# A change to a kernel

A Trainium2 kernel in Tile. Each change is traced through the code before it is run; then its result is given, and at the end why.

## The inputs

From the reference program:

~~~python
kernel_name = 'mk_seq_preln_d2_jaxref_r8_b7c2e4'
~~~

The reference program's inputs, by name, type and shape:

~~~text
L0_attn_x: float32 [8, 1024, 128]
L0_attn_Wq: float32 [256, 128]
L0_attn_Wkv_down: float32 [64, 128]
L0_attn_Wk_up: float32 [256, 64]
L0_attn_Wv_up: float32 [256, 64]
L0_attn_Wo: float32 [128, 256]
L0_ffn_gate_w: float32 [14, 128]
L0_ffn_w1: float32 [14, 128, 256]
L0_ffn_b1: float32 [14, 256]
L0_ffn_w2: float32 [14, 256, 128]
L0_ffn_b2: float32 [14, 128]
L1_attn_Wq: float32 [128, 128]
L1_attn_Wk: float32 [128, 128]
L1_attn_Wv: float32 [128, 128]
L1_attn_Wo: float32 [128, 128]
L1_ffn_router_w: float32 [8, 128]
L1_ffn_W1: float32 [8, 128, 512]
L1_ffn_b1: float32 [8, 512]
L1_ffn_W2: float32 [8, 512, 128]
L1_ffn_b2: float32 [8, 128]
~~~

## The kernel

This version passes the check below. Parts that the changes do not touch are left out, as marked.

~~~python
from contextlib import ExitStack
from types import SimpleNamespace
import concourse.bass as bass
import concourse.tile as tile
from concourse import mybir
from concourse._compat import with_exitstack
F32 = mybir.dt.float32
BF16 = mybir.dt.bfloat16
U32 = mybir.dt.uint32
AF = mybir.ActivationFunctionType
ALU = mybir.AluOpType
AX = mybir.AxisListType
# ... lines 13 to 16 left out
D = 128
# ... lines 18 to 67 left out
):
# ... lines 69 to 132 left out
    def looked_up(table, nt, engine, top):
        held = {}
        def value(j):
            if j not in held:
                n = min(6, nt - j)
                _, values = nc.values_load_multi_w_load_instructions(
                    table[0:1, j:j + n], engines=[engine], min_val=0, max_val=top,
# ... lines 140 to 142 left out
            return held.pop(j)
# ... lines 144 to 157 left out
    with ExitStack() as ph:
        wts = ph.enter_context(tc.tile_pool(name="a_w", bufs=1))
# ... lines 160 to 165 left out
            engines={mybir.EngineType.PE, mybir.EngineType.DVE, mybir.EngineType.Activation}
        ))
        def pinned(f, *args, **kw):
            return tc.keep_in_program_order(f(*args, **kw))
        wkd_sb = wts.tile([R0, D], F32, name="wkd_sb")
        nc.scalar.dma_start(out=wkd_sb, in_=wkd)
        wku_sb = wts.tile([R0, 2 * P], F32, name="wku_sb")
        nc.scalar.dma_start(out=wku_sb, in_=wku)
        wq_sb = wts.tile([P, 2 * P], F32, name="wq_sb")
        nc.scalar.dma_start(out=wq_sb, in_=wq)
        wvu_sb = wts.tile([R0, 8 * HD0], F32, name="wvu_sb")
        nc.scalar.dma_start(out=wvu_sb, in_=wvu)
        wo0_sb = wts.tile([P, 2, D], F32, name="wo0_sb")
        nc.scalar.dma_start(out=wo0_sb, in_=wo0.rearrange("(g p) d -> p g d", p=P))
        gate_sb = wts.tile([P, E0], F32, name="gate_sb")
        nc.scalar.dma_start(out=gate_sb, in_=gate)
        ones_h = wts.tile([P, P], BF16, name="ones_h")
        nc.gpsimd.memset(ones_h, 1.0)
        wk_sb, wv_sb = (wts.tile([D, 8 * HD0], F32, name=name) for name in ("wk_sb", "wv_sb"))
        def load_rest():
            for b in range(1, NB):
                pinned(nc.sync.dma_start, out=xs[b], in_=x[b].rearrange("(c p) d -> p c d", p=P))
            pinned(nc.sync.dma_start, out=blob, in_=blob0)
            nil = work.tile([P, TI0 * D], F32, name="nil", tag="nums", bufs=1)
            pinned(nc.gpsimd.memset, nil, 0.0)
            pinned(
                nc.gpsimd.dma_start,
                out=rows_in[:E0 * REG0, :].rearrange("(e r) d -> e r d", e=E0)[:, :TW0, :].rearrange(
                    "e (p i) d -> p e (i d)", i=TI0
                ),
                in_=nil.unsqueeze(1).to_broadcast([P, E0, TI0 * D]),
            )
            pinned(
                nc.gpsimd.dma_start,
                out=rows_in[E0 * REG0:, :].rearrange("(p i) d -> p (i d)", i=TI0), in_=nil,
            )
        vs, outs = {}, {}
        qTs, kTs, nmps, nbs = {}, {}, {}, {}
        def bank(shape=(P, BLK), name="big"):
            return big.tile(list(shape), F32, name=name, tag="big")
        class Norm:
            def __init__(self, b, c0, n, xn, xt):
                self.b, self.c0, self.n, self.xn, self.xt = b, c0, n, xn, xt
                self.off = stat0.tile([P, n], F32, name=f"off{n}", bufs=3)
                self.st = stat0.tile([P, n, 6], F32, name=f"bnst{n}", bufs=2)
            def stats(self, i, n=2):
                for j in range(i, i + n):
                    nc.vector.bn_stats(self.st[:, j, :], xs[self.b][:, self.c0 + j, :])
                for j in range(i, i + n):
                    nc.vector.bn_aggr(mvs[self.b][:, self.c0 + j, :], self.st[:, j, :])
            def power(self):
                cs = slice(self.c0, self.c0 + self.n)
                ve = stat0.tile([P, self.n], F32, name=f"ve{self.n}")
                nc.vector.tensor_scalar(ve, mvs[self.b][:, cs, 1], LN_EPS, None, ALU.add)
                pinned(nc.gpsimd.tensor_tensor, rstds[self.b][:, cs], ve, mhalf[:, :self.n], ALU.pow)
            def offset(self):
                cs = slice(self.c0, self.c0 + self.n)
                nc.vector.scalar_tensor_tensor(
                    self.off, mvs[self.b][:, cs, 0], -1.0, rstds[self.b][:, cs], ALU.mult, ALU.mult
                )
            def scaled(self, i, shared=False):
                for j in (i, i + 1):
                    c = self.c0 + j
                    if shared and j % 2:
                        nc.vector.tensor_scalar(
                            self.xn[:, c, :], xs[self.b][:, c, :], mvs[self.b][:, c, 0:1],
                            rstds[self.b][:, c:c + 1], ALU.subtract, ALU.mult,
                        )
                        continue
                    nc.scalar.activation(
                        self.xn[:, c, :], xs[self.b][:, c, :], AF.Identity, bias=self.off[:, j:j + 1],
                        scale=rstds[self.b][:, c:c + 1],
                    )
            def turned(self, i, n=CPK):
                tp = bank((P, n, P), "tp")
                for j in range(n):
                    nc.tensor.transpose(tp[:, j, :], self.xn[:, self.c0 + i + j, :], ident)
                c = self.c0 + i
                nc.scalar.copy(self.xt[:, c * P:(c + n) * P], tp.rearrange("p c t -> p (c t)"))
        def combined_weights():
# ... lines 246 to 253 stand in the diff
                vs[b] = work.tile([P, CPB, 8 * HD0], F32, name="v")
            for i in range(2):
                c = 2 * c2 + i
                nc.tensor.matmul(
                    ps[:, i, :], lhsT=xT[b][:, c * P:(c + 1) * P], rhs=wv_sb, start=True, stop=True
                )
            nc.scalar.copy(vs[b][:, 2 * c2:2 * c2 + 2, :], ps)
        def project(n, of_k, h):
            b, g = divmod(n, 2)
            if n not in kTs:
                qTs[n] = work.tile([P, T], F32, name="qT", bufs=3)
                kTs[n] = work.tile([P, T], F32, name="kT", bufs=3)
            dst, w = (kTs, wk_sb) if of_k else (qTs, wq_sb)
            cols = slice(h * BLK, (h + 1) * BLK)
            ps = bank(name="prj")
            nc.tensor.matmul(ps, lhsT=w[:, g * P:(g + 1) * P], rhs=xT[b][:, cols], start=True, stop=True)
            nc.scalar.copy(dst[n][:, cols], ps)
        def largest(n, qc, kb, hp, pools=(big, big)):
            if n not in nmps:
                nmps[n] = stat0.tile([P, 4, CPB, 2], F32, name="nmp")
                nbs[n] = work.tile([P, T], BF16, name="nb")
            for h, pool in zip((2 * hp, 2 * hp + 1), pools):
                r = slice(32 * h, 32 * h + 32)
                ps = pool.tile([P, BLK], F32, name="big" if pool is big else "st")
                nc.tensor.matmul(
                    ps, lhsT=qTs[n][r, qc * P:(qc + 1) * P], rhs=kTs[n][r, kb * BLK:(kb + 1) * BLK],
                    start=True, stop=True,
                )
                nc.vector.tensor_reduce(nmps[n][:, h, qc, kb:kb + 1], ps, AX.X, ALU.max, negate=True)
        spreading = []
        def spread(n, qb):
            nm = stat0.tile([P, 4, CPK], F32, name="nm")
            spreading.append((n, qb, nm))
            nc.vector.tensor_reduce(nm, nmps[n][:, :, qb * CPK:(qb + 1) * CPK, :], AX.X, ALU.min)
        def spread_rows():
            n, qb, nm = spreading.pop(0)
            ps = bank(name="nmt")
            nc.tensor.transpose(ps[:4 * CPK, :P], nm.rearrange("p h c -> p (h c)"), ident)
            parts = [stat0.tile([4 * CPK, P], BF16, name=f"part{i}") for i in range(3)]
            rest = stat0.tile([4 * CPK, P], F32, name="rest_m")
            nc.vector.tensor_copy(parts[0], ps[:4 * CPK, :P])
            nc.vector.tensor_tensor(rest, ps[:4 * CPK, :P], parts[0], ALU.subtract)
            nc.vector.tensor_copy(parts[1], rest)
            nc.vector.tensor_tensor(parts[2], rest, parts[1], ALU.subtract)
# ... lines 298 to 304 stand in the diff
        def scores(n, qb, kc, heads, e):
            cols = slice(qb * BLK, (qb + 1) * BLK)
            for h, pool in heads:
                r = slice(32 * h, 32 * h + 32)
                r3 = slice(32 * h, 32 * h + 3)
                st = pool.tile([P, BLK], F32, name="st" if pool is sc else "big")
                nc.tensor.matmul(st, lhsT=ones_h[r3, :], rhs=nbs[n][r3, cols], start=True, stop=False)
                nc.tensor.matmul(
                    st, lhsT=kTs[n][r, kc * P:(kc + 1) * P], rhs=qTs[n][r, cols], start=False, stop=True
                )
                nc.scalar.activation(e[:, h, :], st, AF.Exp, scale=SCALE0)
        vds, tops = {}, []
        def weigh(n, qb, kc, e, den, half=None):
            b, g = divmod(n, 2)
            key = (n, qb, den)
            if kc == (1 if den else 0):
                vds[key] = pvd.tile([P, BLK], F32, name="den" if den else "num")
            cols = slice(0, BLK) if half is None else slice(half * BLK // 2, (half + 1) * BLK // 2)
            for h in range(4):
                c0 = (4 * g + h) * HD0
                nc.tensor.matmul(
                    vds[key][32 * h:32 * h + 32, cols],
                    lhsT=ones[:, :HD0] if den else vs[b][:, kc, c0:c0 + HD0], rhs=e[:, h, cols],
                    start=kc == (1 if den else 0), stop=kc == CPB - 1 and half != 0,
                )
        def settle(n, qb, pieces):
            b, g = divmod(n, 2)
            if (b, 0) not in outs:
                outs[b, 0] = work.tile([P, 2, T], F32, name="outT", bufs=1)
            out_b, top = outs[b, 0], tops.pop(0)
            s = work.tile([P, BLK], F32, name="dens", bufs=1)
            nc.scalar.copy(s, vds.pop((n, qb, True)))
            w = BLK // pieces
            def divide(i):
                cols = slice(i * w, (i + 1) * w)
                nc.vector.reciprocal(s[:, cols], s[:, cols])
                pinned(
                    nc.gpsimd.tensor_tensor,
                    out_b[:, g, qb * BLK + i * w:qb * BLK + (i + 1) * w], top[:, cols], s[:, cols], ALU.mult,
                )
            return [lambda i=i: divide(i) for i in range(pieces)]
        def numerator(n, qb):
            s = work.tile([P, BLK], F32, name="nums", bufs=1)
            nc.scalar.copy(s, vds.pop((n, qb, False)))
            tops.append(s)
        moving = []
        restart = wts.tile([P, E0, CPB + 1], F32, name="restart")
        nc.gpsimd.memset(restart, 1.0)
        nc.gpsimd.memset(restart[:, :, 0], 0.0)
        class Finish:
            def __init__(self, b, c0, n):
                self.b, self.c0, self.n = b, c0, n
                self.shape = [P, n, E0]
                self.flat = "p c e -> p (c e)"
            def project(self, i, n=CPK):
                b, c0 = self.b, self.c0 + i
                ps = bank((P, n, D), "op")
                for j in range(n):
                    c = c0 + j
                    for g in range(2):
                        nc.tensor.matmul(
                            ps[:, j, :], lhsT=outs[b, 0][:, g, c * P:(c + 1) * P], rhs=wo0_sb[:, g, :],
                            start=g == 0, stop=g == 1,
                        )
                xv = xs[b][:, c0:c0 + n, :]
                nc.vector.tensor_tensor(xv, ps, xv, ALU.add)
            def norm(self):
                b = self.b
                if (b, 1) not in outs:
                    outs[b, 1] = work.tile([P, CPB, D], F32, name="xn2", bufs=2)
                    xT[b] = work.tile([P, T], F32, name="xT")
                self.xn = outs[b, 1]
                return Norm(b, self.c0, self.n, self.xn, xT[b])
            def tile(self, name, shape=None, **kw):
                return stat0.tile([P, CPB, *(shape or self.shape)[2:]], F32, name=name, **kw)[:, :self.n]
            def logits(self):
                lg = bank(self.shape, "lg")
                for j in range(self.n):
                    c = self.c0 + j
                    nc.tensor.matmul(
# ... lines 385 to 413 left out
            def third(self):
                cand = self.tile("cand")
                nc.vector.tensor_tensor(
                    cand, self.rest, self.top2.unsqueeze(2).to_broadcast(self.shape), ALU.is_lt
                )
                nc.vector.tensor_tensor(cand, cand, self.indices(), ALU.max)
                self.cand = cand
            def fourth(self):
                self.oh2 = self.choose(1, self.cand)
            def exponential2(self):
                self.e2 = self.tile("e2", [P, self.n])
                nc.scalar.activation(self.e2, self.top2, AF.Exp)
            def softmax(self):
                self.p1, self.p2 = (self.tile(name, [P, self.n]) for name in ("p1", "p2"))
                nc.vector.tensor_reduce(self.p1, self.ex, AX.X, ALU.add)
                nc.vector.reciprocal(self.p1, self.p1)
                nc.vector.tensor_tensor(self.p2, self.e2, self.p1, ALU.mult)
            def weights(self):
                s = self.tile("s12", [P, self.n])
                nc.vector.tensor_tensor(s, self.p1, self.p2, ALU.add)
                nc.vector.tensor_scalar(s, s, 1e-10, None, ALU.max)
                nc.vector.reciprocal(s, s)
                for k, p in enumerate((self.p1, self.p2)):
                    nc.vector.tensor_tensor(shares[:, k, self.b, self.c0:self.c0 + self.n], p, s, ALU.mult)
            def count(self):
                n = self.n
                both, ahead = (
                    stat0.tile([P, E0, CPB + 1], F32, name=name, bufs=1) for name in ("both", "ahead")
                )
                if n < CPB:
                    nc.vector.memset(both, 0.0)
                nc.vector.tensor_copy(both[:, :, 0], counts)
                nc.vector.tensor_tensor(
                    both[:, :, 1:n + 1].rearrange("p e c -> p c e"), self.oh1, self.oh2, ALU.add
                )
                flat = "p e c -> p (e c)"
                nc.vector.tensor_tensor_scan(
                    ahead.rearrange(flat), restart.rearrange(flat), both.rearrange(flat), 0.0, ALU.mult, ALU.add
                )
                nc.vector.tensor_copy(counts, ahead[:, :, CPB])
                self.both, self.ahead = both[:, :, 1:n + 1], ahead[:, :, :n]
            def rank(self):
                ps = bank([P, E0, self.n], "rk")
                nc.tensor.matmul(
                    ps.rearrange("p e c -> p (e c)"), lhsT=below, rhs=self.both, start=True, stop=False
                )
                nc.tensor.matmul(
                    ps.rearrange("p e c -> p (e c)"), lhsT=ones, rhs=self.ahead, start=False, stop=True
                )
                self.picks = []
                for oh in (self.oh1, self.oh2):
                    pick = self.tile("cand")
                    nc.vector.tensor_tensor(pick, ps.rearrange("p e c -> p c e"), oh, ALU.mult)
                    self.picks.append(pick)
            def places(self):
                n, b, c0 = self.n, self.b, self.c0
                ats = [stat0.tile([P, CPB], U32, name=f"at{k}") for k in range(2)]
                for k in range(2):
                    mine = ranks[:, k, b, c0:c0 + n]
                    nc.vector.tensor_reduce(mine, self.picks[k], AX.X, ALU.add)
                    to = self.tile("to", [P, n])
                    nc.vector.scalar_tensor_tensor(
                        to, chosen[:, k, b, c0:c0 + n], float(UNIT * REG0), mine, ALU.mult, ALU.add
                    )
                    nc.vector.tensor_scalar(ats[k][:, :n], to, float(TW0), None, ALU.add)
                xn = self.xn
                def move(j, k):
                    ins = nc.gpsimd.indirect_dma_start(
                        out=rows_in, out_offset=bass.IndirectOffsetOnAxis(ap=ats[k][:, j:j + 1], axis=0),
                        in_=xn[:, c0 + j, :], in_offset=None,
                    )
                    tc.declare_no_dep(ins.ins, group="rows_in", reason="rows are distinct")
                    tc.add_to_no_dep_group("rows_in", ins.ins)
                    tc.keep_in_program_order(ins)
                moving.extend(lambda j=j, k=k: move(j, k) for k in range(2) for j in range(n))
            def choice(self):
                return [
                    self.logits, self.first, self.exponentials, self.second, self.third, self.fourth,
                    self.exponential2, self.count, self.rank, self.places, self.softmax, self.weights,
                ]
# ... lines 494 to 499 stand in the diff
            n, qb = blocks[j // HALVES]
            i = j % HALVES
            largest(n, qb * CPK + i // 4, (i // 2) % 2, 1 - i % 2, **kw)
# ... lines 503 to 509 stand in the diff
        for f in norms:
            f.offset()
# ... lines 512 to 524 stand in the diff
            elif j == HALVES + 1:
                spread_rows()
            if j >= 4 and j % 2 == 0 and beside:
                beside.pop(0)()
        todo = {h: [] for h in range(STEPS)}
        for h, piece in enumerate(beside):
            todo[h].append(piece)
        def at(h, f, *args):
            todo[h].append(lambda: f(*args))
        def normalised(h0, norm, stats, power, offset, scaled, turned):
            for i, h in enumerate(stats):
                at(h0 + h, lambda i=i: norm[0].stats(2 * i))
            at(h0 + power, lambda: norm[0].power())
            at(h0 + offset, lambda: norm[0].offset())
            for i, h in enumerate(scaled):
                at(h0 + h, lambda i=i: norm[0].scaled(2 * i))
            for i, h in enumerate(turned):
                at(h0 + h, lambda i=i: norm[0].turned(CPK * i))
        def start_norm(b, norms):
            xn = work.tile([P, CPB, D], F32, name="xn", bufs=1)
            xT[b] = work.tile([P, T], F32, name="xT")
            norms.append(Norm(b, 0, CPB, xn, xT[b]))
        def prepare(b):
            h0, norm = 64 * (b - 1), []
            at(h0, start_norm, b, norm)
            normalised(h0, norm, (0, 2, 4, 6), 6, 10, (11, 12, 13, 14), (13, 16))
            for (of_k, i), h in zip(((True, 0), (False, 0), (True, 1), (False, 1)), (20, 21, 24, 25)):
                at(h0 + h, project, 2 * b, of_k, i)
            for i, h in enumerate((32, 33, 36, 37)):
                at(h0 + h, values, b, i)
            h1 = h0 + (64 if b < NB - 1 else 48)
            for (of_k, i), h in zip(((True, 0), (False, 0), (True, 1), (False, 1)), (0, 1, 4, 5)):
                at(h1 + h, project, 2 * b + 1, of_k, i)
        def complete(b):
            h0, f, norm = 64 * (b + 1), Finish(b, 0, CPB), []
            at(h0 + 8, f.project, 0)
            at(h0 + 17, f.project, CPK)
            at(h0 + 10, lambda: norm.append(f.norm()))
            normalised(h0, norm, (12, 14, 20, 22), 22, 26, (27, 28, 29, 30), (29, 32))
            hs = (36, 38, 37, 42, 46, 50, 47, 54, 56, 58, 62, 66)
            if b == NB - 2:
                hs = (33, 34, 34, 38, 39, 40, 40, 41, 42, 43, 44, 45)
            for h, piece in zip(hs, f.choice()):
                at(h0 + h, piece)
        def last_half():
            h0, f, norm = 64 * (NB - 1), Finish(NB - 1, 0, CPK), []
            at(h0 + 46, f.project, 0)
            at(h0 + 46, lambda: norm.append(f.norm()))
            normalised(h0, norm, (47, 47), 47, 48, (48, 49), (50,))
            for h, piece in zip((51, 52, 53, 53, 54, 55, 55, 56, 57, 58, 59, 60), f.choice()):
                at(h0 + h, piece)
        for b in range(NB):
            if b:
                complete(b - 1)
            if b + 1 < NB:
# ... lines 580 to 585 stand in the diff
                for hp in range(2):
                    quiet = h + LEAD >= STEPS
                    if hp == 0:
                        e = work.tile([P, 4, BLK], F32, name="e", bufs=4)
# ... lines 590 to 595 stand in the diff
                        if weighing is not None:
                            weigh(*weighing, den=False, half=hp)
                            if hp == 1 and weighing[2] == CPB - 1:
                                numerator(*weighing[:2])
                    elif hp == 0:
                        weigh(*weighing, den=False)
                    elif summing is not None:
                        weigh(*summing, den=True)
                        if summing[2] == CPB - 1:
                            dividing = settle(*summing[:2], pieces=8)
                            dividing.pop(0)()
                    for _ in range(2 if quiet else h % 2):
                        if dividing:
                            dividing.pop(0)()
                    if kc % 2 == 1 and hp == 1:
                        for i in range(4):
                            if not quiet:
                                pinned(nc.gpsimd.tensor_tensor, first[:, i, :], first[:, i, :], e[:, i, :], ALU.add)
                            elif h < STEPS - 1:
                                nc.vector.tensor_tensor(first[:, i, :], first[:, i, :], e[:, i, :], ALU.add)
                    if hp == 1:
                        weighing = (n, qb, kc, e)
                        if kc % 2 == 0:
                            first = e
                        else:
                            summing = (n, qb, kc, first)
                    if moving and (quiet or h % 4 == 2):
                        moving.pop(0)()
                    if not quiet and h % HALVES == (HALVES - 1 - LEAD) % HALVES:
                        spread(*blocks[(h + LEAD) // HALVES])
                    if spreading and h % HALVES == (HALVES + 1 - LEAD) % HALVES:
                        spread_rows()
                    for piece in todo.pop(h):
                        piece()
                    h += 1
        n, qb = blocks[-1]
        weigh(n, qb, CPB - 2, first, den=True)
        weigh(*weighing, den=True)
        weigh(*weighing, den=False)
        f = Finish(NB - 1, CPK, CPK)
        norm = f.norm()
        s = work.tile([P, BLK], F32, name="dens", bufs=1)
        num, den = (vds.pop((n, qb, d)) for d in (False, True))
        for i in range(CPK + 1):
            if i < CPK:
                cols = slice(i * P, (i + 1) * P)
                nc.vector.reciprocal(s[:, cols], den[:, cols])
                nc.vector.tensor_tensor(
                    outs[NB - 1, 0][:, n % 2, qb * BLK + i * P:qb * BLK + (i + 1) * P], num[:, cols], s[:, cols],
                    ALU.mult,
                )
            if i:
                f.project(i - 1, 1)
                norm.stats(i - 1, 1)
        norm.power()
        norm.offset()
        for i in range(0, CPK, 2):
            norm.scaled(i, shared=True)
        norm.turned(0)
        for piece in f.choice():
            piece()
        for piece in moving:
            piece()
    wts1 = ctx.enter_context(tc.tile_pool(name="c_w", bufs=1, side="right"))
    wq1_sb = wts1.tile([P, D], F32, name="wq1_sb")
    wkv_sb = wts1.tile([P, 2 * D], F32, name="wkv1_sb")
    wo_sb = wts1.tile([P, 2, D], F32, name="wo1_sb")
    router_sb = wts1.tile([P, E1], F32, name="router_sb")
    low = wts1.tile([SUB, 2, SUB], BF16, name="low")
    later = wts1.tile([SUB, SUB], BF16, name="later")
    no_state = wts1.tile([P, H1 * VW], F32, name="no_state")
    restart1 = wts1.tile([P, E1, CPB + 1], F32, name="restart1")
    vas = [wts1.tile([P, PAIR * H1, 2, 16], F32, name=f"va{i}") for i in range(4)]
    nil1 = wts1.tile([P, TI0, RW1], F32, name="nil1")
    counts1 = keep.tile([P, E1], F32, name="counts1")
    rows1 = dram.tile([ROWS1, RW1], F32, name="rows1")
    def load_layer1():
        nc.sync.dma_start(out=wq1_sb, in_=wq1)
        nc.sync.dma_start(out=wkv_sb, in_=wkv1)
        nc.sync.dma_start(out=wo_sb, in_=wo1)
# ... lines 676 to 702 left out
    with ExitStack() as ph:
# ... lines 704 to 723 left out
        def turn(t):
# ... lines 725 to 728 left out
            nc.scalar.copy(xt, ps.rearrange("p i t -> p (i t)"))
# ... lines 730 to 740 left out
            ps = py_ps.tile([P, TI0, D], F32, name="py")
# ... lines 742 to 769 left out
                    to = work.tile([P, half], F32, name="to", bufs=1)
# ... lines 771 to 779 left out
        ):
# ... lines 781 to 783 left out
            t = ahead.pop(0)
            ready = [(t, turn(t))]
            for j in range(NT0):
# ... lines 787 to 790 left out
                if ahead:
                    t = ahead.pop(0)
                    ready.append((t, turn(t)))
                (t, xt), w = ready.pop(0), weights.pop(0)
                made.append((j, t, w, hidden0(w, xt)))
                if len(made) > 1:
                    output0(*made.pop(0))
# ... lines 798 to 806 left out
            output0(*made.pop(0))
# ... lines 808 to 813 left out
    with ExitStack() as ph:
# ... lines 815 to 853 left out
        def normalise(dst, p):
            off, rs = norms.pop(p)
# ... lines 856 to 867 left out
        def behind_within(ins):
            if products:
                behind(ins, products.pop(), mybir.DependencyClass.Sync)
# ... lines 871 to 902 left out
        def transposed(dst, src):
# ... lines 904 to 906 left out
            nc.scalar.copy(dst, tp.rearrange("p c t -> p (c t)"))
# ... lines 908 to 910 left out
        def front_transposed(p):
            xTs[p] = xt = work.tile([P, TP], F32, name="xTp", bufs=3)
            transposed(xt, xns.pop(p))
        def front_project(p):
            qks[p] = qk = work.tile([P, 2, TP], F32, name="qk", bufs=4)
            ps = pm.tile([P, 2, TP], F32, name="qk_ps", tag="pm")
            for i, w in enumerate((wq1_sb, wkv_sb[:, :D])):
# ... lines 918 to 922 left out
        def keys_values(p):
            ps = pm.tile([P, 2, PAIR, D], F32, name="kv_ps", tag="pm")
            xt = xTs.pop(p)
# ... lines 926 to 932 left out
            for s in range(2):
                r = slice(SUB * s, SUB * s + SUB)
                nc.scalar.copy(
                    vas[p % 4][r, :, s, :HD1], ps[r, 0].rearrange("p c (h m) -> p (c h) m", h=H1)
                )
            nc.scalar.copy(kk, ps[:, 1])
# ... lines 939 to 983 left out
        def within(p):
            oT = pm.tile([P, PAIR, 2, 2, SUB], F32, name="oT", tag="pm")
            am = ams.pop(p)
# ... lines 987 to 997 left out
            nc.scalar.copy(oTs[p], oT.rearrange("p c r l t -> p c r (l t)"))
        def turned(p):
            os_[p] = o = pm.tile([P, PAIR, 2, 4, 2, VW], F32, name="o", tag="pm")
            oT = oTs.pop(p)
            for i in range(PAIR):
                for _, s in halves():
                    cols = slice(i * P + SUB * s, i * P + SUB * s + SUB)
                    state = states.pop((p, i, s)).rearrange("p (l r g m) -> p l r g m", l=2, r=2, g=4)
# ... lines 1006 to 1015 left out
        def divide(p):
            o = os_.pop(p)
# ... lines 1018 to 1030 left out
        def att_transposed(p):
# ... lines 1032 to 1036 left out
            nc.scalar.copy(atts[p], tp.rearrange("p c (l t) -> p c l t", l=2))
        def project_out(p):
            attT = atts.pop(p)
            py = pm.tile([P, PAIR, D], F32, name="py", tag="pm")
# ... lines 1041 to 1130 left out
        def move(row, at, c):
# ... lines 1132 to 1138 left out
            last = next(
                i for i in reversed(nc.cur_bb.bb.instructions) if i.engine == ins.engine and i.name not in moves
# ... lines 1141 to 1150 left out
        def scatter(n):
            for _ in range(n):
                if moving:
                    moving.pop(0)()
# ... lines 1155 to 1173 left out
        def pieces(t, slot):
            for f in slots.pop((t, slot), ()):
# ... lines 1176 to 1275 left out
    with ExitStack() as ph:
# ... lines 1277 to 1279 left out
        def tiles1(main, first, last):
# ... lines 1281 to 1324 left out
                ps = py_ps.tile([P, TI0, D], F32, name="py")
# ... lines 1326 to 1331 left out
                at = work.tile([P, TI0], U32, name="to", bufs=4)
# ... lines 1333 to 1347 left out
            ):
                made, ahead = [], [fetch1(j) for j in range(first, min(first + 4, last))]
                t = ahead.pop(0)
                ready = [(t, stage1(first), turn1(t))]
                for j in range(first, last):
                    if j + 4 < last:
                        ahead.append(fetch1(j + 4))
                    if ahead:
                        t = ahead.pop(0)
                        ready.append((t, stage1(j + 1), turn1(t)))
                    t, w, xt = ready.pop(0)
                    made.append((t, w, hidden1(w, xt)))
                    if len(made) > 1:
                        output1(*made.pop(0))
                output1(*made.pop(0))
# ... lines 1363 to 1390 left out
        ps = psum.tile([P, E1], F32, name="pc", tag="pc")
        nc.tensor.matmul(ps, lhsT=ones, rhs=n, start=True, stop=True)
# ... lines 1393 to 1408 left out
    before = psum.tile(full, F32, name="pc", tag="pc")
    nc.tensor.matmul(before.rearrange(flat), lhsT=v.below, rhs=at.rearrange(flat), start=True, stop=True)
# ... lines 1411 to 1426 left out
    to = res.tile([P, NCHUNK], F32, name="to_d")
# ... lines 1428 to 1449 left out
        py = psum.tile([P, CPK, D], F32, name="py")
# ... lines 1451 to 1543 left out
~~~

## The check

Each version is built for the chip and then run in the instruction-level simulator with its race detector on. The run must end, and the outputs must be finite and agree with the reference within bounds. A version can fail by a data race, a semaphore race, a deadlock, NaN or inf, wrong values, a read of memory that it has not written, or a refusal by the build. The simulator fills memory that was never written with NaN and refuses most reads of bytes that still belong to an earlier tile. Tile gives a tile its slot at its first write; tiles of one tag take their slots in the order in which the code first writes them, while other ready work may be reordered; a deadlock over slots is found when the kernel is built.

## Change 1, to the kernel above

~~~diff
--- before.py
+++ after.py
@@ -246,8 +246,7 @@
             ps = bank((P, 2, 8 * HD0), "lat")
             for i, w in enumerate((wku_sb, wvu_sb)):
                 nc.tensor.matmul(ps[:, i, :], lhsT=wkd_sb, rhs=w, start=True, stop=True)
-            nc.scalar.copy(wk_sb, ps[:, 0, :])
-            nc.scalar.copy(wv_sb, ps[:, 1, :])
+            return [lambda w=w, i=i: nc.scalar.copy(w, ps[:, i, :]) for i, w in enumerate((wk_sb, wv_sb))]
         def values(b, c2):
             ps = bank((P, 2, 8 * HD0), "val")
             if c2 == 0:
@@ -298,7 +297,8 @@
             for i in range(3):
                 for h in range(4):
                     row = 32 * h + i
-                    nc.sync.dma_start(
+                    engine = (nc.scalar, nc.sync, nc.gpsimd)[i] if (n, qb) == blocks[0] else nc.sync
+                    engine.dma_start(
                         out=nbs[n][row:row + 1, qb * BLK:(qb + 1) * BLK].rearrange("o (c t) -> o c t", c=CPK),
                         in_=parts[i][CPK * h:CPK * (h + 1), :],
                     )
@@ -494,6 +494,7 @@
         blocks = [(n, qb) for n in range(2 * NB - 2) for qb in range(2)]
         blocks += [(2 * NB - 2, 0), (2 * NB - 1, 0), (2 * NB - 2, 1), (2 * NB - 1, 1)]
         LEAD = 24
+        START = 19
         HALVES = 16
         STEPS = len(blocks) * HALVES
         def smax_step(j, **kw):
@@ -503,7 +504,7 @@
         xn = work.tile([P, CPB, D], F32, name="xn", bufs=1)
         xT[0] = work.tile([P, T], F32, name="xT")
         norms = [Norm(0, c0, CPK, xn, xT[0]) for c0 in (0, CPK)]
-        combined_weights()
+        weights_ready = combined_weights()
         for f in norms:
             f.stats(0, CPK)
             f.power()
@@ -512,13 +513,14 @@
             for i in range(0, CPK, 2):
                 f.scaled(i, shared=True)
             f.turned(0)
+            weights_ready.pop(0)()
         for of_k, h in ((False, 0), (True, 0), (True, 1)):
             project(0, of_k, h)
         load_rest()
         beside = [lambda: project(0, False, 1)]
         beside += [lambda c2=c2: values(0, c2) for c2 in range(CPB // 2)]
         beside += [lambda of_k=of_k, h=h: project(1, of_k, h) for h in range(2) for of_k in (True, False)]
-        for j in range(LEAD):
+        for j in range(START):
             smax_step(j, pools=(big, sc))
             if j == HALVES - 1:
                 spread(*blocks[0])
@@ -580,6 +582,7 @@
                 prepare(b + 1)
         last_half()
         weighing, summing, dividing = None, None, []
+        late_steps = list(range(START, LEAD))
         h = 0
         for n, qb in blocks:
             for kc in range(CPB):
@@ -590,6 +593,8 @@
                     if not quiet:
                         scores(n, qb, kc, ((2 * hp, sc), (2 * hp + 1, sc)), e)
                         smax_step(h + LEAD)
+                        if late_steps:
+                            smax_step(late_steps.pop(0))
                     elif hp == 0:
                         scores(n, qb, kc, ((0, sc), (2, big), (1, sc), (3, big)), e)
                     if kc % 2 == 0:
~~~

### Trace

1. Hunks in order.
 - `combined_weights` no longer copies PSUM tile `lat` (tag "big") into `wk_sb` and `wv_sb`; it returns two lambdas that do.
 - `spread_rows`: for `blocks[0]`, the DMAs from `parts[0]`, `parts[1]`, `parts[2]` into `nbs[n]` are issued from scalar, sync and gpsimd.
 - New constant `START = 19`.
 - The returned list is kept as `weights_ready`, and one entry is popped after each `f.turned(0)`.
 - The lead loop runs `range(START)`, which also changes how many `beside` entries it pops.
 - `late_steps` holds 19..23, popped one per main-loop step after `smax_step(h + LEAD)`, with the default pools `(big, big)`.

2. Deferred copies. The comprehension is `lambda w=w, i=i: nc.scalar.copy(w, ps[:, i, :])` over `(wk_sb, wv_sb)`. `w` and `i` are bound as defaults, and `ps` is a local of one call, never rebound. Entry 0 writes `wk_sb` from `ps[:, 0, :]`, entry 1 writes `wv_sb` from `ps[:, 1, :]`, the same halves as before. `norms` has two entries, for `c0 in (0, CPK)`, so both lambdas are popped. Is either weight read earlier? The first reader of `wk_sb` is `project(0, True, 0)`, after the loop. `wv_sb` is read by `values`, run from `beside` at j = 6 or later. Both writes are traced before their reads, so Tile has producers to order against. The two halves come from separate `start=True` matmuls in one bank. The second clears status bits but not data, and neither half accumulates afterwards, so the late read sees the finished data.

3. Does the longer life of `lat` block a slot? Its shape is [128, 2, 256] F32, 2048 bytes per partition, one bank. First writes run `lat`, `tp` of the first norm, `tp` of the second, then `prj`. Scalar order is: scaled pieces, copy of `tp` one, copy of `lat` half 0, scaled pieces, copy of `tp` two, copy of `lat` half 1. While `lat` is held, each `tp` needs one more slot, and `tp` one is released by its own copy before anything else is required of it. Two slots from a free pool are therefore enough, and no `prj` precedes the last `lat` copy in the code. One slot would be a deadlock; strict rotation over exactly two would be as well. The `bufs` of `big` lies in left-out lines 160 to 165. The quiet branch of `scores` takes big tiles for heads 2 and 3, but each is evacuated separately and proves no count. This stays a small residue: the printed lines show no failure.

4. The DMA change. `(n, qb) == blocks[0]` compares with (0, 0); `blocks` is assigned before the first call at j = 17. The operands are `parts[i][CPK * h:CPK * (h + 1), :]`, [4, 128] BF16, and one row of `nbs[n]`, a BF16 tile, viewed as [1, 4, 128]. Dtypes match, so there is no cast, and a plain copy is legal on all three queues. The later destination dims stay inside one partition. Rows 32h+i are distinct for the 12 transfers, so the different queues never write common bytes.

5. Can `scores` read a row before it lands? The reader is `rhs=nbs[n][r3, cols]`, rows 32h..32h+2, which now depends on three queues. The Trainium skill's DMA page says issue order gives no completion order and that the full completion count must be waited for. Each row is a traced write to the tile with its own dependency, and Tile emits the waits. No order between queues is assumed. `parts[2]` is produced by a vector `tensor_tensor` traced before the gpsimd DMA. The scalar DMA waits on the vector write of `parts[0]`, whose chain goes through the `nmt` transpose and the reductions of steps 0..15, all traced earlier. The gpsimd DMA sits beside pinned memset and DMA work whose inputs do not come from later rows. No back edge appears.

6. Lead loop with real numbers. CPK is 4 (BLK 512 over P 128). CPB is 8, since HALVES is 16 with two hp per kc. Steps 0..18 run. `j == HALVES - 1` is 15 and calls `spread(*blocks[0])`, after steps 0..15 filled qc 0..3. `j == HALVES + 1` is 17 and calls `spread_rows()`. Both lie below 19, so the first block's `nbs` columns are written before h = 0.

7. `beside` counts 1 + 4 + 4 = 9 pieces. Formerly even j from 4 to 22 offered ten pops, enough for all nine. Now j = 4, 6, ..., 18 gives eight. Is the ninth, `project(1, False, 1)`, lost? `for h, piece in enumerate(beside): todo[h].append(piece)` places it at `todo[0]`, ahead of anything `prepare` appends. Its target `qTs[1]` exists from piece six. The second half of its columns is first read by `largest(1, qc >= 4, ...)`. Block 2 is (1, 0), steps 32..47; block 3 is (1, 1), from step 48, met at h = 24. `scores` of (1, 1) comes later still. The write at h = 0 precedes them. It reads `xT[0]`; `xT[1]` is first written by `turned` at h = 13, after that read in code order.

8. Late steps. h = 0 runs step 24 then 19; h = 1 runs 25, 20; h = 2 runs 26, 21; h = 3 runs 27, 22; h = 4 runs 28, 23. Afterwards the list is empty and false. All are in block 1, (0, 1). Step 19 has i = 3, giving qc 4, kb 1, hp 0; step 23 has i = 7, giving qc 5, kb 1, hp 0. Each writes its own `nmps[0][:, h, qc, kb]` elements, disjoint from steps 24..28, which have qc 6 or 7. Query columns from 512 up come from `project(0, False, 1)` at j = 4.

9. Is the block 1 maximum complete when reduced? `h % HALVES == (HALVES - 1 - LEAD) % HALVES` is 7, and at h = 7 it calls `spread(*blocks[1])`. By then 19..23 ended at h = 4 and step 31 ran earlier in h = 7. All 16 steps 16..31 are traced before the reduction over qc 4..7. `spread_rows` follows at h = 9, and `scores` of (0, 1) begins at h = 16. Had the late list extended past h = 7, NaN would result; it holds five entries, so this is closed. `nmps[1]` is first made at h = 8, after `spread` has read `nmps[0]`.

10. PSUM use of the late steps. Each `largest` takes two big tiles, and each is drained by its own vector `tensor_reduce` with no later partner needed. Four per step queue instead of two, which costs time and holds nothing. The two heads use different row strips but different PSUM tiles, so the row-tile bank rule is kept. `quiet` is false at h = 0..4, so every late step runs.

11. Weighing. No missing write, lost piece or unordered pair was found. The riskiest new access is the `spread` read of `nmps[0]` at h = 7, closed by `late_steps = list(range(START, LEAD))` emptying at h = 4. The remaining doubt is the unseen slot count of `big` while `lat` is held. The forecast is that the version passes.

Verdict before the run: it passes the check (chance of passing: 90 in 100).

### Result

The version passed the check. It also gave the right result on a Trainium2 chip.

## Why change 1 passed

A near version read memory that it had not written, or went out of bounds:

~~~text
RuntimeError: Attempt to read data for sbuf tensor nmp_226 (id: 60) accessed memory that's partially uninitialized
~~~

From that version to this one:

~~~diff
--- before.py
+++ after.py
@@ -594,5 +594,5 @@
                         scores(n, qb, kc, ((2 * hp, sc), (2 * hp + 1, sc)), e)
                         smax_step(h + LEAD)
-                        if late_steps and h % 2:
+                        if late_steps:
                             smax_step(late_steps.pop(0))
                     elif hp == 0:
~~~

The lead loop now stops at step 18. Steps 19 to 23 of block (0, 1) are traced inside the main loop, yet `spread(*blocks[1])` still fires at h = (15 - 24) % 16 = 7 and reduces all of `nmps[0][:, :, 4:8, :]`. Tile orders a read only after writes traced before it, so all sixteen steps 16 to 31 must precede that call in the code.

`if late_steps:` keeps this right: steps 19, 20, 21, 22, 23 run at h = 0 to 4, and step 31 runs earlier in the same h = 7. Had a late step been traced later, nothing could have pulled it ahead of the reduction.

The near version had `if late_steps and h % 2:`. Its pops fall at h = 1, 3, 5, 7, 9. Step 22 is just in time at h = 7, but step 23 runs at h = 9. It gives qc 5, kb 1, hp 0, so heads 0 and 1 of that element were unwritten when `spread` reduced them. The message reports `nmp_226` as "partially uninitialized". It names the tensor and not the reader, so `spread` is the likely reader.

The rule comes from the code (trace order and the step count) and from the message. The version before the change was safe because `range(LEAD)` finished step 23 before h = 0.

The trace in hindsight. The forecast was right. Step 9 decided it, with the counts of step 8: the list empties at h = 4 and the read is at h = 7.

Step 9, "NaN would result": the near version is that case, and the simulator refused the read with a RuntimeError before any NaN was reported.

Step 3 rested on the unprinted `bufs` of `big`; the pass settles that the build found no slot deadlock while `lat` is held. Its claims about one slot or strict rotation over two are guesses, not run. The pass also supports steps 4 and 5: DMAs on three queues into distinct `nbs` rows gave no race in the simulator, and the chip result was right.

To carry over. When producer steps are moved out of a prologue and drained a few per loop trip, list the trip of each one and check that the last is traced before the trip whose code reads the whole buffer.
